# A change to a kernel

A Trainium2 kernel in raw Bass. Each change is traced through the code before it is run; then its result is given, and at the end why.

## The inputs

From the reference program:

~~~python
kernel_name = 'mk_seq_preln_d1_jaxref_r4_d8db09'
~~~

The reference program's inputs, by name, type and shape:

~~~text
L0_attn_x: float32 [8, 1024, 512]
L0_attn_W_to_kv: float32 [128, 512]
L0_attn_W_compress: float32 [64, 128]
L0_attn_ln_gamma: float32 [64]
L0_attn_ln_beta: float32 [64]
L0_attn_W_q_comp: float32 [64, 64]
L0_attn_W_kv_comp: float32 [128, 64]
L0_attn_W_comp2lat: float32 [128, 64]
L0_attn_W_out_res: float32 [512, 128]
L0_attn_b_out_res: float32 [512]
L0_ffn_W1: float32 [2048, 512]
L0_ffn_W2: float32 [512, 2048]
L0_ffn_W3: float32 [2048, 512]
~~~

## The kernel

This version passes the check below. Parts that the changes do not touch are left out, as marked.

~~~python
from contextlib import ExitStack
import numpy as np
import concourse.bass as bass
from concourse import mybir
F32 = mybir.dt.float32
F32R = mybir.dt.float32r
F16 = mybir.dt.float16
BF16 = mybir.dt.bfloat16
I32 = mybir.dt.int32
ALU = mybir.AluOpType
ACT = mybir.ActivationFunctionType
AX = mybir.AxisListType
NC = 16
NH = 16
EPS = 1e-5
WTK, WCT, WQ, WK, WV, WCL, WOR, GB, BIAS, NSM = 0, 512, 576, 640, 704, 832, 896, 1408, 1410, 1922
HAD, IDN, IDD, MSK, NCST = 0, 128, 256, 320, 576
class Program:
    ENG = ("tensor", "vector", "scalar", "gpsimd", "sync")
    def __init__(self, nc, ctx):
        self.nc, self.ctx = nc, ctx
        self.queue = {e: [] for e in self.ENG}
        self.sems, self.count = {}, {}
    def sem(self, name):
        if name not in self.sems:
            self.sems[name] = self.ctx.enter_context(self.nc.semaphore(name))
            self.count[name] = 0
        return self.sems[name]
    def put(self, eng, fn, waits, sem, by=1):
        self.sem(sem)
        self.count[sem] += by
        self.queue[eng].append((fn, [w for w in waits if w is not None], sem, by))
        return sem, self.count[sem]
    def play(self, eng_name, eng):
        seen = {}
        for fn, waits, sem, by in self.queue[eng_name]:
            for s, v in waits:
                if seen.get(s, 0) < v:
                    eng.wait_ge(self.sems[s], v)
                    seen[s] = v
            fn(eng).then_inc(self.sems[sem], by)
def build_kernel(nc, x, xT, w13, w2, small, cst, tab, out):
    with ExitStack() as ctx:
        P = Program(nc, ctx)
        def sb(name, shape, dt):
            return ctx.enter_context(nc.sbuf_tensor(name, shape, dt))
        WA = sb("WA", [128, NH * 2048], F16)
        W2 = sb("W2s", [128, NH, 2, 512], F16)
# ... lines 49 to 51 left out
        hd = sb("hd", [128, 512], F32)
# ... lines 53 to 55 left out
        Q = sb("Q", [128, 512], F32R)
        Kh = sb("Kh", [128, 1024], F32R)
        Kl = sb("Kl", [128, 1024], F32R)
        V = sb("V", [128, 8, 128], F16)
        xraw = sb("xraw", [128, 2, 512], F32)
        xh = sb("xh", [128, 512], F32R)
        xl = sb("xl", [128, 512], F32R)
        VT = sb("VT", [128, 512], F32R)
        xs = sb("xs", [128, 512], F32)
        xnp = sb("xnp", [128, 2, 512], F16)
        PB = sb("PB", [128, 1024], F32)
        Ph = sb("Ph", [128, 1024], F16)
        Pl = sb("Pl", [128, 1024], F16)
        PT = sb("PT", [128, 2, 1024], F16)
        oh = sb("oh", [128, 128], F32R)
        ol = sb("ol", [128, 128], F32R)
        Mh = sb("Mh", [128, 512], F32R)
        Ml = sb("Ml", [128, 512], F32R)
        bb = sb("bb", [128, 512], F32)
        Wc = sb("Wc", [128, 4, 128], F32R)
        Wph = sb("Wph", [128, 4, 128], F32R)
        Wpl = sb("Wpl", [128, 4, 128], F32R)
        cs = sb("cst_s", [128, NCST], F32)
        id16 = sb("id16", [128, 128], F16)
        raw = sb("raw", [128, 2, 1024], F32)
        nhad = sb("nhad", [128, 128], F32)
        st = sb("st", [128, 160], F32)
        sti = sb("sti", [128, 160], I32)
        afs = sb("afs", [128, 80], F32)
        pbias = sb("pbias", [128, 4], F32)
        xTc = xs
        rows = W2[:, :, :, :].rearrange("p a b c -> p (a b c)").bitcast(F32).rearrange("p (h c) -> p h c", h=8)
        wsm = xnT[1][:, :, :, :].rearrange("p a b c -> p (a b c)").bitcast(F32)
        wn = xnT[1][:, :, :, :].rearrange("p a b c -> p (a b c)")
        Fw = WA[:, :].bitcast(F32)
        F0, F1 = Fw[:, 0:8192], Fw[:, 8192:16384]
        XY = ctx.enter_context(nc.psum_tensor("XY", [128, 1024], F32))
        PG = ctx.enter_context(nc.psum_tensor("PG", [128, 512], F32))
        PU = ctx.enter_context(nc.psum_tensor("PU", [128, 512], F32))
        PD = ctx.enter_context(nc.psum_tensor("PD", [128, 4, 512], F32))
        X, Y = XY[:, 0:512], XY[:, 512:1024]
        X16, Y16 = X.bitcast(F16), Y.bitcast(F16)
        had, idn = cs[:, HAD:HAD + 128], cs[:, IDN:IDN + 128]
        idd, msk = cs[:, IDD:IDD + 64], cs[:, MSK:MSK + 256]
        gam, bet = wsm[:, GB:GB + 1], wsm[:, GB + 1:GB + 2]
        def mm(parts, waits, sem="pe"):
            def go(e):
                for o, l, r, a, z in parts:
                    last = e.matmul(o, l, r, start=a, stop=z)
                return last
            return P.put("tensor", go, waits, sem)
        def tr(parts, ident, waits, sem="pe"):
            def go(e):
                for o, i in parts:
                    last = e.transpose(o, i, ident)
                return last
            return P.put("tensor", go, waits, sem)
        def act(o, i, func, waits, sem="act", **kw):
            return P.put("scalar", lambda e: e.activation(o, i, func, **kw), waits, sem)
        def tt(o, a, b, op, waits, sem="dve", eng="vector"):
            return P.put(eng, lambda e: e.tensor_tensor(o, a, b, op), waits, sem)
        def ts(o, a, s1, s2, op0, op1, waits, sem="dve"):
            if op1 is None:
                return P.put("vector", lambda e: e.tensor_scalar(o, a, s1, None, op0), waits, sem)
            return P.put("vector", lambda e: e.tensor_scalar(o, a, s1, s2, op0, op1), waits, sem)
        def stt(o, a, s, b, op0, op1, waits, sem="dve"):
            return P.put("vector", lambda e: e.scalar_tensor_tensor(o, a, s, b, op0, op1), waits, sem)
        def red(o, i, op, waits, sem="dve", **kw):
            return P.put("vector", lambda e: e.tensor_reduce(o, i, AX.X, op, **kw), waits, sem)
        def dma(o, i, waits, sem):
            return P.put("sync", lambda e: e.dma_start(o, i), waits, sem, 16)
        def rsqrt(v, y, t, ti, waits):
            k = ts(ti, v.bitcast(I32), 1, None, ALU.logical_shift_right, None, waits)
# ... lines 129 to 131 left out
            for _ in range(3):
                if one:
                    k = ts(t, y, y, v, ALU.mult, ALU.mult, [k, kv])
                    k = ts(y, t, 1.5, y, ALU.add, ALU.mult, [k])
                else:
                    k = tt(t, y, y, ALU.mult, [k])
                    k = tt(t, t, v, ALU.mult, [k, kv])
                    k = stt(y, t, 1.5, y, ALU.add, ALU.mult, [k])
            return k
        T = {}
        T["Xfree"] = T["Yfree"] = None
        def load_x(n):
            for t in range(4):
                r = (n % 2) * 4 + t
                w = [T["store", n - 2, t]] if n >= 2 else ([T["mx", NH - 1]] if n else [])
                T["x", n, t] = dma(ring[:, r, :], x[(n * 4 + t) * 128:(n * 4 + t + 1) * 128, :], w, f"d_x{r}")
        def xsrc(n, k):
            return (sil, hd)[k - 2][:, :] if n == 0 and k >= 2 else xraw[:, k % 2, :]
        def load_xT(n, k):
            if n == 0:
                T["xT", n, k] = dma(xsrc(n, k), xT[n, :, k, :], [], f"d_xT{k}")
                return
            w = [T["xl", n, k - 2] if k >= 2 else T["xl", n - 1, k + 2 if n > 1 else k]]
            T["xT", n, k] = dma(xraw[:, k % 2, :], xT[n, :, k, :], w, f"d_xT{k % 2}")
        k_sm = dma(wsm[:, 0:NSM], small, [], "d_small")
        for q in range(4):
            load_xT(0, q)
        k_cst = dma(cs[:, :], cst, [], "d_cst")
        for q in range(4):
            T["w2", q] = dma(F1[:, q * 2048:(q + 1) * 2048], w2[:, q * 2048:(q + 1) * 2048], [], f"d_w2{q}")
            if q == 1:
                load_x(0)
                k_tab = [dma(t[:, :], tab[i], [], f"d_tab{i}") for i, t in enumerate((cosT, sinT))]
        k_i16 = act(id16[:, :], idn, ACT.Copy, [k_cst])
        k_nh = act(nhad[:, :], had, ACT.Copy, [k_cst], scale=-1.0)
        R = ring[:, 4:8, :].rearrange("p a b -> p (a b)")
        G, U = PG[:, :], PU[:, :]
        def small_c():
            m1, m2 = st[:, 0:1], st[:, 1:2]
            k1 = red(m1, wsm[:, WTK:WTK + 512], ALU.add, [k_sm])
            k2 = red(m2, wsm[:, WCT:WCT + 64], ALU.add, [k_sm])
            k1 = ts(m1, m1, 1.0 / 512, None, ALU.mult, None, [k1])
            k2 = ts(m2, m2, 1.0 / 64, None, ALU.mult, None, [k2])
            kt = ts(R[:, 0:512], wsm[:, WTK:WTK + 512], m1, None, ALU.subtract, None, [k1])
            kc = ts(R[:, 512:576], wsm[:, WCT:WCT + 64], m2, None, ALU.subtract, None, [k2])
            T["km"] = mm([(G[:, k * 64:(k + 1) * 64], R[:, k * 128:(k + 1) * 128], R[:, 512:576], True, True)
                          for k in range(4)], [kt, kc])
        def small_c2():
            km, xv = T["km"], G[:, 0:256].rearrange("p (k c) -> p k c", k=4)
            kh = act(Wc[:, :, 0:64], xv, ACT.Copy, [km])
            T["Wc"] = tt(Wc[:, :, 64:128], xv, Wc[:, :, 0:64].bitcast(F32), ALU.subtract, [kh])
        def small_p():
            wf = R[:, 576:1088].rearrange("p (i c) -> p i c", i=4)
            wg = R[:, 1088:1600].rearrange("p (i c) -> p i c", i=4)
            for i, base in ((0, WQ), (2, WK)):
                src = wsm[:, base:base + 64]
                for h in range(2):
                    ts(wf[:, i, h * 64:h * 64 + 64], src, 1.0, None, ALU.mult, None, [k_sm])
                    ts(wf[:, i + 1, h * 64:h * 64 + 32], src[:, 32:64], -1.0, None, ALU.mult, None, [k_sm])
                    k = ts(wf[:, i + 1, h * 64 + 32:h * 64 + 64], src[:, 0:32], 1.0, None, ALU.mult, None, [k_sm])
            kb = mm([(U[:, i:i + 1], wf[0:64, i, :], bet[0:64, :], True, True) for i in range(4)], [k])
            T["pbias"] = P.put("vector", lambda e: e.tensor_copy(pbias[:, :], U[:, 0:4]), [kb], "dve")
            kg = ts(wg, wf, gam, None, ALU.mult, None, [k])
            kh = act(Wph[:, :, :], wg, ACT.Copy, [kg])
            T["Wp"] = tt(Wpl[:, :, :], wg, Wph[:, :, :].bitcast(F32), ALU.subtract, [kh])
        def small_m():
            ka = tt(R[:, 0:512], wsm[:, WTK:WTK + 512], wsm[:, WOR:WOR + 512], ALU.add, [k_sm, T["km"]])
            k1 = mm([(U[0:64, :], wsm[:, WCL:WCL + 64], R[:, 0:512], True, True)], [ka, T["pbias"]])
            kt = act(R[0:64, 1088:1600], U[0:64, :], ACT.Copy, [k1, T["Wp"]])
            k2 = mm([(G, wsm[0:64, WV:WV + 128], R[0:64, 1088:1600], True, True)], [kt, T["Wc"]])
            kM = act(R[:, 0:512], G, ACT.Copy, [k2, k1])
            T["m2"] = kM, kt
        def small_m2():
            kM, kt = T["m2"]
            kb = mm([(U, bet[0:64, :].broadcast_to([64, 128]), R[0:64, 0:512], True, True)], [kM, kt])
            kg = ts(R[:, 576:1088], R[:, 0:512], gam, None, ALU.mult, None, [kM])
            kh = act(Mh[:, :], R[:, 576:1088], ACT.Copy, [kg])
            T["bb"] = tt(bb[:, :], U, wsm[:, BIAS:BIAS + 512], ALU.add, [kb])
            T["M"] = tt(Ml[:, :], R[:, 576:1088], Mh[:, :].bitcast(F32), ALU.subtract, [kh])
        def attention(n):
            c, first = n % 2, n == 0
            pos = c * 512
            def stats():
                if n:
                    load_x(n)
            def xstats(ts_):
# ... lines 218 to 222 left out
                for t in ts_:
                    r = (n % 2) * 4 + t
                    k = P.put("vector", lambda e, t=t: e.bn_aggr(st[:, 32 + 2 * t:34 + 2 * t], st[:, 8 + 6 * t:14 + 6 * t]),
                              [T["xs1", n, t]], "dve")
                T["xst", n] = k
                if n:
                    bias(ts_)
            def bias(ts_):
                for t in ts_:
                    r = (n % 2) * 4 + t
                    T["xb", n, t] = tt(ring[:, r, :], ring[:, r, :], bb[:, :], ALU.add,
                                       [T["xs1", n, t], T["bb"]], "pool", "gpsimd")
            def conv(k):
                def go():
                    w = [T["xT", n, k], T["cp", n, k - 1] if k else T.get(("cp", n - 1, 3))]
                    T["xh", n, k] = act(xh[:, :], xsrc(n, k), ACT.Copy, w)
                    T["xl", n, k] = tt(xl[:, :], xsrc(n, k), xh[:, :].bitcast(F32), ALU.subtract,
                                       [T["xh", n, k], w[1]])
                    if n and k < 2:
                        load_xT(n, k + 2)
                return go
            def cproj(k):
                def go():
                    T["cp", n, k] = mm([(X, Wc[:, k, :], xh[:, :], k == 0, False),
                                        (X, Wc[:, k, :], xl[:, :], False, k == 3)],
                                       [T["xl", n, k], T["Wc"]] + ([T.pop("Xfree")] if k == 0 else []))
                return go
            def latent():
                T["cT"] = act(xTc[:, :], X, ACT.Copy, [T["cp", n, 3], T.get("xsfree")])
                T["Xfree"] = T["cT"]
            def latent2():
                T["ct"] = mm([(Y[:, t * 64:t * 64 + 64], xTc[:, t * 128:(t + 1) * 128], idd, True, True)
                              for t in range(4)], [T["cT"], T.pop("Yfree"), k_cst])
                c0 = PB[:, 0:256]
                T["c0"] = T["Yfree"] = act(c0, Y[:, 0:256], ACT.Copy, [T["ct"], T.get("PBfree"), T.get("Ph")])
            def squares():
                c0, c1 = PB[:, 0:256], PB[:, 256:512]
                k = tt(c1, c0, c0, ALU.mult, [T["c0"], T.get("PBfree")])
                T["sq"] = red(st[:, 40:44], c1.rearrange("p (t c) -> p t c", t=4), ALU.add, [k])
            def norm1():
# ... lines 263 to 275 left out
            def vT():
                k = tr([(X16[:, t * 128:(t + 1) * 128], V[:, 4 * c + t, :]) for t in range(4)], id16[:, :],
                       [T["V", n], T.pop("Xfree"), k_i16])
                T["VT"] = act(VT[:, :], X16[:, 0:512], ACT.Copy, [k, T.get("VTfree")], scale=1.0 / 256)
                T["Xfree"] = T["VT"]
            def proj(i):
                def go():
                    T["pj", i] = mm([(X, Wph[:, i, :], VT[:, :], True, False), (X, Wpl[:, i, :], VT[:, :], False, True),
                                     (Y, Wph[:, i + 1, :], VT[:, :], True, False), (Y, Wpl[:, i + 1, :], VT[:, :], False, True)],
                                    [T["VT"], T.pop("Xfree"), T.pop("Yfree"), T["Wp"]])
                    T["VTfree"] = T["pj", i]
                    a, b = PB[:, 0:512], PB[:, 512:1024]
                    ka = stt(a, X, pbias[:, i:i + 1], cosT[:, pos:pos + 512], ALU.add, ALU.mult,
                             [T["pj", i], T["V", n], T.get("rope"), T["pbias"], k_tab[0]])
                    T["Xfree"] = ka
                    kb = stt(b, Y, pbias[:, i + 1:i + 2], sinT[:, pos:pos + 512], ALU.add, ALU.mult,
                             [T["pj", i], T.get("rope"), T.get("PBfree"), k_tab[1]])
                    T["Yfree"] = kb
                    k = tt(a, a, b, ALU.add, [ka, kb])
                    if i == 0:
                        kq = act(Q[:, :], a, ACT.Copy, [k, T.get("Qfree")])
                        T["Q"] = tt(Q[64:128, :], a[64:128, :], Q[64:128, :].bitcast(F32), ALU.subtract, [kq])
                    else:
                        kk = act(Kh[:, pos:pos + 512], a, ACT.Copy, [k, T.get("Qfree")])
                        T["K"] = tt(Kl[:, pos:pos + 512], a, Kh[:, pos:pos + 512].bitcast(F32), ALU.subtract, [kk])
                    T["rope"] = T["Q"] if i == 0 else T["K"]
                return go
            def tile(ti):
                t, ns = ti % 4, ti + 1
                W = max(256, ns * 128)
# ... lines 306 to 323 left out
                def exps():
# ... lines 325 to 331 left out
                    for a in range(0, w, 512):
                        z = min(w, a + 512)
                        T["Ph", a] = T["Ph"] = act(Ph[:, a:z], PB[:, a:z], ACT.Copy, [k, T.get("Tlast")], scale=4096.0)
                def low():
                    w = ns * 128
                    for a in range(0, w, 512):
                        z = min(w, a + 512)
                        T["Pl", a] = T["Pl"] = stt(Pl[:, a:z], PB[:, a:z], 4096.0, Ph[:, a:z], ALU.mult, ALU.subtract,
                                                   [T["Ph", a], T.get("Tlast")])
                    T["PBfree"] = T["Pl"]
                    k = ts(rinv, rsum, float(2 ** 20), None, ALU.mult, None, [T["exp", ti % 2], T.get(("x2", ti % 2))])
                    T["rinv", ti % 2] = P.put("vector", lambda e: e.reciprocal(rinv, rinv), [k], "dve")
                def trans(g):
                    s0, s1 = 4 * g, min(ns, 4 * g + 4)
                    m = s1 - s0
                    k = tr([(Y16[:, (h * m + s) * 128:(h * m + s + 1) * 128], (Ph, Pl)[h][:, (s0 + s) * 128:(s0 + s + 1) * 128])
                            for h in range(2) for s in range(m)], id16[:, :], [T["Pl", 512 * g], T.pop("Yfree")])
                    T["Tlast"] = k
                    k = act(PT[:, g, 0:2 * m * 128], Y16[:, 0:2 * m * 128], ACT.Copy, [k, T.get(("PVg", g))])
                    T["Yfree"] = T["PT", g] = k
# ... lines 352 to 377 left out
                def xtr():
                    T["XT"] = k = tr([(X16[:, (h * 4 + j) * 128:(h * 4 + j + 1) * 128], xnp[:, h, j * 128:(j + 1) * 128])
                                      for h in range(2) for j in range(4)], id16[:, :], [T["xn16"], T.pop("Xfree")])
                    k = act(xnT[n % 2][:, :, :, t * 128:(t + 1) * 128], X16.rearrange("p (h j c) -> p h j c", h=2, j=4),
                            ACT.Copy, [k, T.get(("Uend", n - 2))] + ([T["wt", NH - 1]] if n == 1 else []))
                    T["Xfree"] = T["xn", n, t] = k
# ... lines 384 to 407 left out
        def col0(t, i):
            return st[:, 64 + 4 * t + i:65 + 4 * t + i]
        def scores0(t):
            W, s = max(256, t * 128 + 128), PD[:, t, :]
            q = Q[:, t * 128:(t + 1) * 128]
            T["Qfree"] = k = mm([(s[:, 0:W], q, Kh[:, 0:W], True, False), (s[:, 0:W], q, Kl[:, 0:W], False, True)],
                                [T["Q"], T["K"]])
            d = s[:, t * 128:(t + 1) * 128]
            T["sc0", t] = tt(d, d, msk[:, 0:128], ALU.add, [k])
        def max0(t):
            k = red(col0(t, 1), PD[:, t, 0:t * 128 + 128], ALU.max, [T["sc0", t]])
            T["max0", t] = ts(col0(t, 0), col0(t, 1), -0.125, None, ALU.mult, None, [k])
        def exp0(t):
            w = t * 128 + 128
            T["exp0", t] = P.put("scalar", lambda e: e.activation(
                E0[t], PD[:, t, 0:w], ACT.Exp, bias=col0(t, 0), scale=0.125, accum_out=col0(t, 1)), [T["max0", t], T["rope"]], "act")
        def high0(t):
            T["Ph0", t] = act(H0[t], E0[t], ACT.Copy, [T["exp0", t]], scale=4096.0)
        def low0(t):
            T["Pl0", t] = T["PBfree"] = T["Pl"] = stt(L0[t], E0[t], 4096.0, H0[t], ALU.mult, ALU.subtract, [T["Ph0", t]])
            k = ts(col0(t, 2), col0(t, 1), float(2 ** 20), None, ALU.mult, None, [T["exp0", t]])
            T["rinv0", t] = P.put("vector", lambda e: e.reciprocal(col0(t, 2), col0(t, 2)), [k], "dve")
        def trans0(t):
            m, g, name = t + 1, t % 2, "XY"[t % 2] + "free"
            b = (X16, Y16)[t % 2]
            T["Tlast"] = T["tr0", t] = k = tr([(b[:, (h * m + s) * 128:(h * m + s + 1) * 128], (H0, L0)[h][t][:, s * 128:(s + 1) * 128])
                                               for h in range(2) for s in range(m)], id16[:, :], [T["Pl0", t], T.pop(name)])
            T["PT0", t] = T[name] = act(PT[:, g, 0:2 * m * 128], b[:, 0:2 * m * 128], ACT.Copy, [k, T.get(("PVg", g))])
        def pv0(t):
            m, g, b = t + 1, t % 2, PD[:, t, 0:128]
            parts = [(b, V[:, s, :], PT[:, g, (h * m + s) * 128:(h * m + s + 1) * 128], (s, h) == (0, 0), (s, h) == (m - 1, 1))
                     for s in range(m) for h in range(2)]
            T["PVg", g] = T["PVlast"] = k = mm(parts, [T["PT0", t], T["exp0", t]])
            k = P.put("vector", lambda e: e.tensor_copy(oh[:, :], b), [k, T.get("opm")], "dve")
            T["o"] = tt(ol[:, :], b, oh[:, :].bitcast(F32), ALU.subtract, [k])
        def outp0(t):
            b, xt = PD[:, t, :], ring[:, t, :]
            T["opm"] = k = mm([(b, oh[:, :], Mh[:, :], True, False), (b, oh[:, :], Ml[:, :], False, False),
                               (b, ol[:, :], Mh[:, :], False, True)], [T["o"], T["M"]])
            k = stt(xt, b, col0(t, 2), xt, ALU.mult, ALU.add, [k, T["rinv0", t], T["xb", 0, t]])
            T["x2", t % 2] = k
            T["bn0", t] = P.put("vector", lambda e: e.bn_stats(st[:, 8 + 6 * t:14 + 6 * t], xt), [k], "dve")
        def norm0():
            for t in range(4):
                k = P.put("vector", lambda e, t=t: e.bn_aggr(st[:, 32 + 2 * t:34 + 2 * t], st[:, 8 + 6 * t:14 + 6 * t]),
                          [T["bn0", t]], "dve")
            var = st[:, 32:40].rearrange("p (t c) -> p t c", t=4)[:, :, 1]
            k = ts(st[:, 80:84], var, EPS, None, ALU.add, None, [k])
            k = rsqrt(st[:, 80:84], st[:, 84:88], st[:, 88:92], sti[:, 4:8], [k])
            T["rs0"] = ts(st[:, 84:88], st[:, 84:88], 1024.0, None, ALU.mult, None, [k])
        def xnorm0(t):
            g = t % 2
            f = (xs, hd)[g][:, :]
            p = (xnp[:, :, :], s16.rearrange("p (h c) -> p h c", h=2))[g]
            k = ts(f, ring[:, t, :], st[:, 32 + 2 * t:33 + 2 * t], st[:, 84 + t:85 + t], ALU.subtract, ALU.mult,
                   [T["rs0"], T["xn0", t - 2] if t > 1 else T["ct"]])
            free = T["XT0", t - 2] if t > 1 else T["tr0", 3]
            k = T["xh16"] = act(p[:, 0, :], f, ACT.Copy, [k, free])
            T["xn0", t] = T["xsfree"] = tt(p[:, 1, :], f, p[:, 0, :], ALU.subtract, [k, free])
        def xtr0(t):
            g, name = t % 2, "XY"[t % 2] + "free"
            b = (X16, Y16)[g]
            p = (xnp[:, :, :], s16.rearrange("p (h c) -> p h c", h=2))[g]
            T["XT"] = T["XT0", t] = k = tr([(b[:, (h * 4 + j) * 128:(h * 4 + j + 1) * 128], p[:, h, j * 128:(j + 1) * 128])
                                            for h in range(2) for j in range(4)], id16[:, :], [T["xn0", t], T.pop(name)])
            o, i = xnT[0][:, :, :, t * 128:(t + 1) * 128], b.rearrange("p (h j c) -> p h j c", h=2, j=4)
            if g:
                k = P.put("vector", lambda e: e.tensor_copy(o, i), [k], "dve")
            else:
                k = act(o, i, ACT.Copy, [k])
            T[name] = T["xn", 0, t] = k
        def butterfly(q, s, op):
            eng, sem = ("gpsimd", "pool") if q == 3 else ("vector", "dve")
            a, b = F1[:, q * 2048:(q + 1) * 2048], F0[:, q * 2048:(q + 1) * 2048]
            src, dst = ((a, b), (b, a))[s]
            pat = "p (g two n) -> p two g n" if s == 0 else "p (two g n) -> p two g n"
            u, v = src.rearrange(pat, two=2, n=512), dst.rearrange(pat, two=2, n=512)
            w = [T["w2", q]] if s == 0 else [T["bf", q, 0, 0], T["bf", q, 0, 1]]
            T["bf", q, s, op] = tt(v[:, op], u[:, 0], u[:, 1], (ALU.add, ALU.subtract)[op], w, sem, eng)
        def butterfly3(g, half, op):
            eng, sem = ("gpsimd", "pool") if g and half else ("vector", "dve")
            o = g * 4096 + half * 1024
            w = [T["bf", 2 * g + i, 1, j] for i in range(2) for j in range(2)]
            T["b3", g, half, op] = tt(F0[:, o + 2048 * op:o + 2048 * op + 1024], F1[:, o:o + 1024], F1[:, o + 2048:o + 3072],
                                      (ALU.add, ALU.subtract)[op], w, sem, eng)
        def nload(h):
            T["nl", h] = dma(rows[:, h % 8, :], w13[:, h, :], [T["nm", h - 8]] if h >= 8 else [], f"d_n{h % 8}")
        def norms(h):
            for w in range(2):
                junk = hT[:, h % 2, w, :].bitcast(BF16)
                c = 96 + w * 16 + h
                T["nm", h] = P.put("scalar", lambda e, w=w, junk=junk, c=c: e.activation(
                    junk, rows[:, h % 8, w * 512:(w + 1) * 512], ACT.Square, accum_out=st[:, c:c + 1]),
                    [T["nl", h], T.get(("nm", h - 2))], "act")
            if h < 8:
                nload(h + 8)
        def scales():
            n2, e, s = st[:, 96:128], sti[:, 16:48], sti[:, 48:80]
            k = ts(n2, n2, 1e-30, 1e30, ALU.max, ALU.min, [T["nm", NH - 1]])
            k = ts(e, n2.bitcast(I32), 23, None, ALU.logical_shift_right, None, [k])
            k = ts(e, e, 1.0, None, ALU.add, None, [k])
            ke = ts(e, e, 1, None, ALU.logical_shift_right, None, [k])
            def power(dst, src, mul, add, waits):
                k = ts(s[:, 0:src.shape[1]], src, mul, add, ALU.mult, ALU.add, waits)
                return ts(dst.bitcast(I32), s[:, 0:src.shape[1]], 23, None, ALU.logical_shift_left, None, [k])
            k = power(st[:, 128:160], e, -1.0, 204.0, [ke])
            k = power(afs[:, 0:16], e[:, 0:16], 1.0, 40.0, [k])
            k = power(afs[:, 16:32], e[:, 0:16], -1.0, 172.0, [k])
            k = tt(e[:, 0:16], e[:, 0:16], e[:, 16:32], ALU.add, [k])
            k = power(afs[:, 32:48], e[:, 0:16], 1.0, -5.0, [k])
            T["sc"] = ts(afs[:, 32:48], afs[:, 32:48], float(np.float32(1.0 / np.sqrt(2048))), None, ALU.mult, None, [k])
        def fwht(j):
            b = (PG, PU)[j % 2]
            lo, hi = j % 8, j // 8
            parts = [(b[:, :], (had, nhad[:, :])[hi & q], F0[:, (8 * q + lo) * 512:(8 * q + lo + 1) * 512],
                      q == 0, q == 1) for q in range(2)]
            T["fm", j] = k = mm(parts, [T["b3", g, i, o] for g in range(2) for i in range(2) for o in range(2)] + [T.get(("fe", j - 2)), k_nh, T["bb"], T["M"]])
            T["fe", j] = k = act(F1[:, j * 512:(j + 1) * 512], b[:, :], ACT.Copy, [k])
            junk = ring[:, 4 + j % 2, :]
            T["mx", j] = P.put("scalar", lambda e: e.activation(junk, F1[:, j * 512:(j + 1) * 512], ACT.Square,
                                                               accum_out=afs[:, 48 + j:49 + j]), [k, T.get(("mx", j - 2)), T["bb"], T["M"]], "act")
        def scale2():
            g, e_ = st[:, 4:5], sti[:, 12:13]
            k = tt(afs[:, 48:64], afs[:, 48:64], afs[:, 32:48], ALU.mult, [T["mx", NH - 1], T["sc"]])
            k = tt(afs[:, 48:64], afs[:, 48:64], afs[:, 32:48], ALU.mult, [k])
            k = red(g, afs[:, 48:64], ALU.max, [k])
            k = P.put("gpsimd", lambda e: e.partition_all_reduce(st[:, 5:6], g, 128, bass.bass_isa.ReduceOp.max), [k], "pool")
            k = ts(st[:, 5:6], st[:, 5:6], 1e-30, 1e30, ALU.max, ALU.min, [k])
            k = ts(e_, st[:, 5:6].bitcast(I32), 23, None, ALU.logical_shift_right, None, [k])
            k = ts(e_, e_, 1.0, None, ALU.add, None, [k])
            k = ts(e_, e_, 1, None, ALU.logical_shift_right, None, [k])
            k = ts(sti[:, 13:14], e_, -1.0, 205.0, ALU.mult, ALU.add, [k])
            k = ts(afs[:, 64:65].bitcast(I32), sti[:, 13:14], 23, None, ALU.logical_shift_left, None, [k])
            k = ts(sti[:, 14:15], e_, 1.0, 49.0, ALU.mult, ALU.add, [k])
            ts(afs[:, 65:66].bitcast(I32), sti[:, 14:15], 23, None, ALU.logical_shift_left, None, [k])
            T["s2"] = ts(afs[:, 32:48], afs[:, 32:48], afs[:, 64:65], None, ALU.mult, None, [k])
        def split2(j):
            f = F1[:, j * 512:(j + 1) * 512]
            k = act(W2[:, j, 0, :], f, ACT.Copy, [T["s2"]], scale=afs[:, 32 + j:33 + j])
            T["W2", j] = stt(W2[:, j, 1, :], f, afs[:, 32 + j:33 + j], W2[:, j, 0, :], ALU.mult, ALU.subtract, [k])
        def wload(h):
            T["wl", h] = dma(raw[:, h % 2, :], w13[:, h, :], [T["wn", h - 2]] if h >= 2 else [], f"d_w{h % 2}")
        def wsplit(h):
            b = h % 2
            for w in range(2):
                r = raw[:, b, w * 512:(w + 1) * 512]
                d = wn[:, b * 2048 + w * 1024:b * 2048 + (w + 1) * 1024]
                s1 = st[:, 128 + w * 16 + h:129 + w * 16 + h]
                k = act(d[:, 0:512], r, ACT.Copy, [T["wl", h], T["sc"], T["bb"], T["M"], T["Wp"], T.get(("wt", h - 2))], scale=s1)
                T["wn", h] = stt(d[:, 512:1024], r, s1, d[:, 0:512], ALU.mult, ALU.subtract, [k, T.get(("wt", h - 2))])
        def wtrans(h, w):
            b = h % 2
            free = T["fm", NH - 1] if h < 8 else T["W2", 2 * h - 15]
            T["wt", h] = k = tr([(Y16[:, i * 128:(i + 1) * 128], wn[:, b * 2048 + w * 1024 + i * 128:b * 2048 + w * 1024 + (i + 1) * 128])
                                 for i in range(8)], id16[:, :], [T["wn", h], T.pop("Yfree"), k_i16])
            d = WA[:, h * 2048 + w * 1024:h * 2048 + (w + 1) * 1024]
            if w:
                k = act(d, Y16, ACT.Copy, [k, free])
            else:
                k = P.put("vector", lambda e: e.tensor_copy(d, Y16), [k, free], "dve")
            T["Yfree"] = T["wp", h, w] = k
        def product(bank, n, h, w, waits, sem):
            base = h * 2048 + w * 1024
            parts = []
            for k in range(4):
                wh = WA[:, base + k * 128:base + (k + 1) * 128]
                wl = WA[:, base + 512 + k * 128:base + 512 + (k + 1) * 128]
                xa, xb_ = xnT[n % 2][:, 0, k, :], xnT[n % 2][:, 1, k, :]
                parts += [(bank[:, :], wh, xa, k == 0, False), (bank[:, :], wh, xb_, False, False),
                          (bank[:, :], wl, xa, False, k == 3)]
            return mm(parts, waits, sem)
        def gate(n, h):
            w = [T["xn", n, t] for t in range(4)] + ([T["wp", h, 0]] if n == 0 else [])
            T["G"] = product(PG, n, h, 0, w + [T.get("silu"), T["fe", NH - 2]], "g")
        def silu(h):
            T["silu"] = act(sil[:, :], PG[:, :], ACT.Silu, [T["G"], T.get("hd")], "silu", scale=afs[:, h:h + 1])
        def up(n, h):
            b = h % 2
            T["U"] = product(PU, n, h, 1, [T.get("hd"), T["fe", NH - 1]] + ([T["wp", h, 1]] if n == 0 else []), "u")
            if h == NH - 1:
                T["Uend", n] = T["U"]
            T["hd"] = stt(hd[:, :], PU[:, :], afs[:, 16 + h:17 + h], sil[:, :], ALU.mult, ALU.mult,
                          [T["U"], T["silu"], T.get("hi"), T.get(("lo", 1 - b))], "hd")
        def halves(h):
            b = h % 2
            T["hi"] = act(hT[:, b, 0, :], hd[:, :], ACT.Copy, [T["hd"], T.get(("D", b))], "hi")
            T["lo", b] = tt(hT[:, b, 1, :], hd[:, :], hT[:, b, 0, :], ALU.subtract, [T["hi"], T.get(("D", b))], "lo")
        def down(n, h):
            b = h % 2
            parts = []
            for t in range(4):
                a, z = hT[:, b, 0, t * 128:(t + 1) * 128], hT[:, b, 1, t * 128:(t + 1) * 128]
                parts += [(PD[:, t, :], a, W2[:, h, 0, :], h == 0, False), (PD[:, t, :], a, W2[:, h, 1, :], False, False),
                          (PD[:, t, :], z, W2[:, h, 0, :], False, h == NH - 1)]
            w = [T["lo", b]] + ([T["W2", h]] if n == 0 else []) + ([T["ev", n - 1]] if n and h == 0 else [])
            T["D", b] = mm(parts, w, "d")
        def finish(n):
            for t in range(4):
                r = (n % 2) * 4 + t
                T["ev", n] = stt(ring[:, r, :], PD[:, t, :], afs[:, 65:66], ring[:, r, :], ALU.mult, ALU.add,
                                 [T["D", (NH - 1) % 2]], "ev")
                T["store", n, t] = dma(out[(n * 4 + t) * 128:(n * 4 + t + 1) * 128, :], ring[:, r, :], [T["ev", n]], f"d_o{r}")
        A = attention(0)
        low = [lambda a=(q, s, op): butterfly(*a) for q in (0, 1, 2) for s in range(2) for op in range(2)]
        low += [lambda a=a: butterfly3(*a) for a in ((0, 0, 0), (0, 0, 1), (0, 1, 0), (0, 1, 1), (1, 0, 0), (1, 0, 1))]
        sq = [lambda h=h: norms(h) for h in range(NH)]
        fw = [lambda j=j: fwht(j) for j in range(NH)]
        def some(jobs, count):
            for _ in range(min(count, len(jobs))):
                jobs.pop(0)()
        for h in range(8):
            nload(h)
        for h in range(2):
            wload(h)
        for s_ in range(2):
            for op in range(2):
                butterfly(3, s_, op)
        A["conv0"]()
        small_c()
        small_p()
        small_c2()
        for k in range(4):
            A[f"cproj{k}"]()
            if k < 3:
                A[f"conv{k + 1}"]()
        some(low, 2)
        A["latent"]()
        A["latent2"]()
        some(low, 2)
        A["xstats"](range(4))
        A["squares"]()
        A["norm1"]()
        small_m()
        some(low, 4)
        A["vT"]()
        some(sq, 4)
        A["projK"]()
        small_m2()
        A["projQ"]()
        A["bias"](range(4))
        some(low, 4)
        for op in range(2):
            butterfly3(1, 1, op)
        some(sq, 4)
        for t in range(4):
            scores0(t)
            max0(t)
        some(low, 3)
        for t in range(4):
            exp0(t)
        for t in range(4):
            high0(t)
            low0(t)
        some(low, 3)
        some(sq, 2)
        for t in range(4):
            trans0(t)
            some(fw, 1)
            if t:
                pv0(t - 1)
                outp0(t - 1)
            some(sq, 1)
        pv0(3)
        outp0(3)
        some(fw, 2)
        some(sq, 1)
        norm0()
        some(fw, 2)
        some(sq, 9)
        for t in range(5):
            if t < 4:
                xnorm0(t)
            if t:
                xtr0(t - 1)
            some(fw, 2)
        scales()
        some(fw, 9)
        wsplit(0)
        scale2()
        wtrans(0, 0)
        split2(0)
        wtrans(0, 1)
        wsplit(1)
        split2(1)
        wload(2)
        wload(3)
        wtrans(1, 0)
        wtrans(1, 1)
        assert not low + sq + fw
        load_xT(1, 0)
        load_xT(1, 1)
        for n in range(NC):
            plan = attention(n + 1) if n + 1 < NC else []
            if n + 2 < NC:
                plan.append((40, lambda: (load_xT(n + 2, 0), load_xT(n + 2, 1))))
# ... lines 703 to 716 left out
            def fill():
                nonlocal slot
                while plan and plan[0][0] <= slot:
                    plan.pop(0)[1]()
                slot += 1
# ... lines 722 to 740 left out
        @block.sync
        def _(eng):
            P.play("sync", eng)
            for s, v in ends:
                eng.wait_ge(P.sems[s], v)
        @block.tensor
        def _(eng):
            P.play("tensor", eng)
        @block.vector
        def _(eng):
            P.play("vector", eng)
        @block.scalar
        def _(eng):
            P.play("scalar", eng)
        @block.gpsimd
        def _(eng):
            P.play("gpsimd", eng)
def constants():
    i = np.arange(128)
    bits = np.array([bin(v).count("1") for v in range(128)])
    had = np.where(bits[i[:, None] & i[None, :]] % 2, -1.0, 1.0)
    two = np.concatenate([np.eye(64), np.eye(64)], 0)
    mask = np.where(np.arange(256)[None, :] <= i[:, None], 0.0, -1e30)
    cst = np.concatenate([had, np.eye(128), two, mask], 1).astype(np.float32)
    inv = np.float32(1) / (10000.0 ** (np.arange(0, 64, 2) / 64)).astype(np.float32)
    ang = (np.arange(1024, dtype=np.float32)[:, None] * inv[None, :]).T.astype(np.float64)
    ang = np.concatenate([ang] * 4, 0)
    return cst, np.stack([np.cos(ang), np.sin(ang)]).astype(np.float32)
def kernel(L0_attn_x, L0_attn_W_to_kv, L0_attn_W_compress, L0_attn_ln_gamma, L0_attn_ln_beta, L0_attn_W_q_comp,
# ... lines 770 to 774 left out
    xT = x.reshape(NC, 512, 4, 128).transpose(0, 3, 2, 1)
# ... lines 776 to 790 left out
    aps = {k: nc.dram_tensor(k, v.shape, mybir.dt.from_np(v.dtype), kind="ExternalInput").ap() for k, v in arrays.items()}
    out = nc.dram_tensor("out", (NC * 512, 512), F32, kind="ExternalOutput").ap()
# ... lines 793 to 796 left out
~~~

## The check

Each version is built for the chip and then run in the instruction-level simulator with its race detector on. The run must end, and the outputs must be finite and agree with the reference within bounds. A version can fail by a data race, a semaphore race, a deadlock, NaN or inf, wrong values, a read of memory that it has not written, or a refusal by the build. The simulator fills memory that was never written with NaN and refuses most reads of bytes that still belong to an earlier tile.

## Change 1, to the kernel above

~~~diff
--- before.py
+++ after.py
@@ -78,7 +78,6 @@
         cs = sb("cst_s", [128, NCST], F32)
         id16 = sb("id16", [128, 128], F16)
         raw = sb("raw", [128, 2, 1024], F32)
-        nhad = sb("nhad", [128, 128], F32)
         st = sb("st", [128, 160], F32)
         sti = sb("sti", [128, 160], I32)
         afs = sb("afs", [128, 80], F32)
@@ -157,13 +156,11 @@
         for q in range(4):
             load_xT(0, q)
         k_cst = dma(cs[:, :], cst, [], "d_cst")
-        for q in range(4):
+        for q in (3, 0, 2, 1):
             T["w2", q] = dma(F1[:, q * 2048:(q + 1) * 2048], w2[:, q * 2048:(q + 1) * 2048], [], f"d_w2{q}")
-            if q == 1:
+            if q == 0:
                 load_x(0)
                 k_tab = [dma(t[:, :], tab[i], [], f"d_tab{i}") for i, t in enumerate((cosT, sinT))]
-        k_i16 = act(id16[:, :], idn, ACT.Copy, [k_cst])
-        k_nh = act(nhad[:, :], had, ACT.Copy, [k_cst], scale=-1.0)
         R = ring[:, 4:8, :].rearrange("p a b -> p (a b)")
         G, U = PG[:, :], PU[:, :]
         def small_c():
@@ -180,6 +177,8 @@
             km, xv = T["km"], G[:, 0:256].rearrange("p (k c) -> p k c", k=4)
             kh = act(Wc[:, :, 0:64], xv, ACT.Copy, [km])
             T["Wc"] = tt(Wc[:, :, 64:128], xv, Wc[:, :, 0:64].bitcast(F32), ALU.subtract, [kh])
+        def small_i():
+            return act(id16[:, :], idn, ACT.Copy, [k_cst])
         def small_p():
             wf = R[:, 576:1088].rearrange("p (i c) -> p i c", i=4)
             wg = R[:, 1088:1600].rearrange("p (i c) -> p i c", i=4)
@@ -232,19 +231,21 @@
                     r = (n % 2) * 4 + t
                     T["xb", n, t] = tt(ring[:, r, :], ring[:, r, :], bb[:, :], ALU.add,
                                        [T["xs1", n, t], T["bb"]], "pool", "gpsimd")
+            def xparts(k):
+                return (Kh[:, 512:1024], Kl[:, 512:1024]) if first and k % 2 else (xh[:, :], xl[:, :])
             def conv(k):
                 def go():
-                    w = [T["xT", n, k], T["cp", n, k - 1] if k else T.get(("cp", n - 1, 3))]
-                    T["xh", n, k] = act(xh[:, :], xsrc(n, k), ACT.Copy, w)
-                    T["xl", n, k] = tt(xl[:, :], xsrc(n, k), xh[:, :].bitcast(F32), ALU.subtract,
-                                       [T["xh", n, k], w[1]])
+                    h, l = xparts(k)
+                    free = T.get(("cp", n, k - 2)) if first else T["cp", n, k - 1] if k else T["cp", n - 1, 3]
+                    T["xh", n, k] = act(h, xsrc(n, k), ACT.Copy, [T["xT", n, k], free])
+                    T["xl", n, k] = tt(l, xsrc(n, k), h.bitcast(F32), ALU.subtract, [T["xh", n, k], free])
                     if n and k < 2:
                         load_xT(n, k + 2)
                 return go
             def cproj(k):
                 def go():
-                    T["cp", n, k] = mm([(X, Wc[:, k, :], xh[:, :], k == 0, False),
-                                        (X, Wc[:, k, :], xl[:, :], False, k == 3)],
+                    T["cp", n, k] = mm([(X, Wc[:, k, :], xparts(k)[0], k == 0, False),
+                                        (X, Wc[:, k, :], xparts(k)[1], False, k == 3)],
                                        [T["xl", n, k], T["Wc"]] + ([T.pop("Xfree")] if k == 0 else []))
                 return go
             def latent():
@@ -433,17 +434,20 @@
             T["Tlast"] = T["tr0", t] = k = tr([(b[:, (h * m + s) * 128:(h * m + s + 1) * 128], (H0, L0)[h][t][:, s * 128:(s + 1) * 128])
                                                for h in range(2) for s in range(m)], id16[:, :], [T["Pl0", t], T.pop(name)])
             T["PT0", t] = T[name] = act(PT[:, g, 0:2 * m * 128], b[:, 0:2 * m * 128], ACT.Copy, [k, T.get(("PVg", g))])
+        O0 = ((oh[:, :], ol[:, :]), (VT[:, 0:128], VT[:, 128:256]))
         def pv0(t):
             m, g, b = t + 1, t % 2, PD[:, t, 0:128]
+            h, l = O0[g]
             parts = [(b, V[:, s, :], PT[:, g, (h * m + s) * 128:(h * m + s + 1) * 128], (s, h) == (0, 0), (s, h) == (m - 1, 1))
                      for s in range(m) for h in range(2)]
             T["PVg", g] = T["PVlast"] = k = mm(parts, [T["PT0", t], T["exp0", t]])
-            k = P.put("vector", lambda e: e.tensor_copy(oh[:, :], b), [k, T.get("opm")], "dve")
-            T["o"] = tt(ol[:, :], b, oh[:, :].bitcast(F32), ALU.subtract, [k])
+            k = P.put("vector", lambda e: e.tensor_copy(h, b), [k, T.get(("op0", t - 2)), T["VTfree"]], "dve")
+            T["o", t] = tt(l, b, h.bitcast(F32), ALU.subtract, [k])
         def outp0(t):
             b, xt = PD[:, t, :], ring[:, t, :]
-            T["opm"] = k = mm([(b, oh[:, :], Mh[:, :], True, False), (b, oh[:, :], Ml[:, :], False, False),
-                               (b, ol[:, :], Mh[:, :], False, True)], [T["o"], T["M"]])
+            h, l = O0[t % 2]
+            T["opm"] = T["op0", t] = k = mm([(b, h, Mh[:, :], True, False), (b, h, Ml[:, :], False, False),
+                                             (b, l, Mh[:, :], False, True)], [T["o", t], T["M"]])
             k = stt(xt, b, col0(t, 2), xt, ALU.mult, ALU.add, [k, T["rinv0", t], T["xb", 0, t]])
             T["x2", t % 2] = k
             T["bn0", t] = P.put("vector", lambda e: e.bn_stats(st[:, 8 + 6 * t:14 + 6 * t], xt), [k], "dve")
@@ -477,7 +481,7 @@
                 k = act(o, i, ACT.Copy, [k])
             T[name] = T["xn", 0, t] = k
         def butterfly(q, s, op):
-            eng, sem = ("gpsimd", "pool") if q == 3 else ("vector", "dve")
+            eng, sem = ("gpsimd", "pool") if q > 1 else ("vector", "dve")
             a, b = F1[:, q * 2048:(q + 1) * 2048], F0[:, q * 2048:(q + 1) * 2048]
             src, dst = ((a, b), (b, a))[s]
             pat = "p (g two n) -> p two g n" if s == 0 else "p (two g n) -> p two g n"
@@ -485,11 +489,17 @@
             w = [T["w2", q]] if s == 0 else [T["bf", q, 0, 0], T["bf", q, 0, 1]]
             T["bf", q, s, op] = tt(v[:, op], u[:, 0], u[:, 1], (ALU.add, ALU.subtract)[op], w, sem, eng)
         def butterfly3(g, half, op):
-            eng, sem = ("gpsimd", "pool") if g and half else ("vector", "dve")
+            eng, sem = ("gpsimd", "pool") if g else ("vector", "dve")
             o = g * 4096 + half * 1024
             w = [T["bf", 2 * g + i, 1, j] for i in range(2) for j in range(2)]
             T["b3", g, half, op] = tt(F0[:, o + 2048 * op:o + 2048 * op + 1024], F1[:, o:o + 1024], F1[:, o + 2048:o + 3072],
                                       (ALU.add, ALU.subtract)[op], w, sem, eng)
+        def butterfly4(i, op):
+            eng, sem = ("gpsimd", "pool") if i < 2 else ("vector", "dve")
+            o = i * 1024
+            w = [T["b3", g, i % 2, i // 2] for g in range(2)] + [T["b3", op, i % 2, j] for j in range(2)]
+            T["b4", i, op] = tt(F1[:, o + 4096 * op:o + 4096 * op + 1024], F0[:, o:o + 1024], F0[:, o + 4096:o + 5120],
+                                (ALU.add, ALU.subtract)[op], w, sem, eng)
         def nload(h):
             T["nl", h] = dma(rows[:, h % 8, :], w13[:, h, :], [T["nm", h - 8]] if h >= 8 else [], f"d_n{h % 8}")
         def norms(h):
@@ -518,10 +528,8 @@
             T["sc"] = ts(afs[:, 32:48], afs[:, 32:48], float(np.float32(1.0 / np.sqrt(2048))), None, ALU.mult, None, [k])
         def fwht(j):
             b = (PG, PU)[j % 2]
-            lo, hi = j % 8, j // 8
-            parts = [(b[:, :], (had, nhad[:, :])[hi & q], F0[:, (8 * q + lo) * 512:(8 * q + lo + 1) * 512],
-                      q == 0, q == 1) for q in range(2)]
-            T["fm", j] = k = mm(parts, [T["b3", g, i, o] for g in range(2) for i in range(2) for o in range(2)] + [T.get(("fe", j - 2)), k_nh, T["bb"], T["M"]])
+            T["fm", j] = k = mm([(b[:, :], had, F1[:, j * 512:(j + 1) * 512], True, True)],
+                                [T["b4", j % 8 // 2, j // 8], T.get(("fe", j - 2)), T["bb"], T["M"]])
             T["fe", j] = k = act(F1[:, j * 512:(j + 1) * 512], b[:, :], ACT.Copy, [k])
             junk = ring[:, 4 + j % 2, :]
             T["mx", j] = P.put("scalar", lambda e: e.activation(junk, F1[:, j * 512:(j + 1) * 512], ACT.Square,
@@ -557,14 +565,14 @@
                 T["wn", h] = stt(d[:, 512:1024], r, s1, d[:, 0:512], ALU.mult, ALU.subtract, [k, T.get(("wt", h - 2))])
         def wtrans(h, w):
             b = h % 2
-            free = T["fm", NH - 1] if h < 8 else T["W2", 2 * h - 15]
+            free = [T["b4", i, op] for i in range(4) for op in range(2)] if h < 8 else [T["W2", 2 * h - 15]]
             T["wt", h] = k = tr([(Y16[:, i * 128:(i + 1) * 128], wn[:, b * 2048 + w * 1024 + i * 128:b * 2048 + w * 1024 + (i + 1) * 128])
                                  for i in range(8)], id16[:, :], [T["wn", h], T.pop("Yfree"), k_i16])
             d = WA[:, h * 2048 + w * 1024:h * 2048 + (w + 1) * 1024]
             if w:
-                k = act(d, Y16, ACT.Copy, [k, free])
+                k = act(d, Y16, ACT.Copy, [k] + free)
             else:
-                k = P.put("vector", lambda e: e.tensor_copy(d, Y16), [k, free], "dve")
+                k = P.put("vector", lambda e: e.tensor_copy(d, Y16), [k] + free, "dve")
             T["Yfree"] = T["wp", h, w] = k
         def product(bank, n, h, w, waits, sem):
             base = h * 2048 + w * 1024
@@ -608,10 +616,11 @@
                                  [T["D", (NH - 1) % 2]], "ev")
                 T["store", n, t] = dma(out[(n * 4 + t) * 128:(n * 4 + t + 1) * 128, :], ring[:, r, :], [T["ev", n]], f"d_o{r}")
         A = attention(0)
-        low = [lambda a=(q, s, op): butterfly(*a) for q in (0, 1, 2) for s in range(2) for op in range(2)]
-        low += [lambda a=a: butterfly3(*a) for a in ((0, 0, 0), (0, 0, 1), (0, 1, 0), (0, 1, 1), (1, 0, 0), (1, 0, 1))]
+        low = [lambda a=(q, s, op): butterfly(*a) for q in (0, 1) for s in range(2) for op in range(2)]
+        low += [lambda a=(0, i, op): butterfly3(*a) for i in range(2) for op in range(2)]
+        low += [lambda a=(i, op): butterfly4(*a) for i in (2, 3) for op in range(2)]
         sq = [lambda h=h: norms(h) for h in range(NH)]
-        fw = [lambda j=j: fwht(j) for j in range(NH)]
+        fw = [lambda j=j: fwht(j) for j in (4, 5, 6, 7, 12, 13, 14, 15, 0, 1, 2, 3, 8, 9, 10, 11)]
         def some(jobs, count):
             for _ in range(min(count, len(jobs))):
                 jobs.pop(0)()
@@ -619,75 +628,85 @@
             nload(h)
         for h in range(2):
             wload(h)
-        for s_ in range(2):
-            for op in range(2):
-                butterfly(3, s_, op)
+        for q in (3, 2):
+            for s_ in range(2):
+                for op in range(2):
+                    butterfly(q, s_, op)
+        small_c()
         A["conv0"]()
-        small_c()
+        small_c2()
+        A["conv1"]()
+        A["cproj0"]()
+        A["conv2"]()
+        A["cproj1"]()
         small_p()
-        small_c2()
-        for k in range(4):
-            A[f"cproj{k}"]()
-            if k < 3:
-                A[f"conv{k + 1}"]()
-        some(low, 2)
+        A["conv3"]()
+        A["cproj2"]()
+        A["cproj3"]()
+        k_i16 = small_i()
         A["latent"]()
+        some(low, 1)
         A["latent2"]()
-        some(low, 2)
         A["xstats"](range(4))
         A["squares"]()
         A["norm1"]()
         small_m()
-        some(low, 4)
+        some(low, 3)
         A["vT"]()
         some(sq, 4)
         A["projK"]()
         small_m2()
+        some(low, 1)
         A["projQ"]()
+        for i in range(2):
+            for op in range(2):
+                butterfly3(1, i, op)
         A["bias"](range(4))
-        some(low, 4)
-        for op in range(2):
-            butterfly3(1, 1, op)
-        some(sq, 4)
+        some(sq, 3)
+        some(low, 3)
         for t in range(4):
             scores0(t)
             max0(t)
-        some(low, 3)
+        some(low, 4)
+        for i in range(2):
+            for op in range(2):
+                butterfly4(i, op)
+        some(low, 1)
         for t in range(4):
             exp0(t)
         for t in range(4):
             high0(t)
             low0(t)
-        some(low, 3)
-        some(sq, 2)
-        for t in range(4):
-            trans0(t)
-            some(fw, 1)
-            if t:
+        some(low, 2)
+        some(sq, 1)
+        for t in range(6):
+            if t < 4:
+                trans0(t)
+            if 0 < t < 5:
                 pv0(t - 1)
-                outp0(t - 1)
+            some(low, 1)
+            if t > 1:
+                outp0(t - 2)
             some(sq, 1)
-        pv0(3)
-        outp0(3)
-        some(fw, 2)
-        some(sq, 1)
         norm0()
-        some(fw, 2)
-        some(sq, 9)
+        some(low, 9)
         for t in range(5):
             if t < 4:
                 xnorm0(t)
             if t:
                 xtr0(t - 1)
             some(fw, 2)
+            some(sq, 1)
+        some(sq, 9)
         scales()
-        some(fw, 9)
         wsplit(0)
+        some(fw, 2)
+        wtrans(0, 0)
+        wtrans(0, 1)
+        some(fw, 4)
         scale2()
-        wtrans(0, 0)
+        wsplit(1)
         split2(0)
-        wtrans(0, 1)
-        wsplit(1)
         split2(1)
         wload(2)
         wload(3)
~~~

### Trace

1. The diff, hunk by hunk.
- `nhad` and its activation go. The `w2` loads run in the order 3, 0, 2, 1. `k_i16` moves into `small_i`.
- `conv`/`cproj` at n=0 use `Kh[:,512:1024]`, `Kl[:,512:1024]` for odd k.
- `pv0`/`outp0` alternate `oh/ol` with `VT[:,0:128]`, `VT[:,128:256]`, keyed `("op0", t)`.
- Butterfly stages move to gpsimd for q>1 and g=1. A new `butterfly4` goes F0 to F1.
- `fwht(j)` becomes one matmul of `had` on `F1[:, j*512..]` into PG or PU.
- `wtrans` waits on all `b4` instead of the last `fm`.
- The `fw` list is permuted to 4,5,6,7,12,13,14,15,0,1,2,3,8,9,10,11, and the driver order changes.

2. Names. `k_i16` is assigned by `k_i16 = small_i()` before `A["vT"]()`, its first use. `nhad` and `k_nh` have no printed use left. On PE, `had` is covered by the `k_cst` wait in `latent2`, which is emitted before any `fwht`.

3. conv at n=0. k=0 and k=2 use xh; k=2 waits `("cp",0,0)`, emitted by `cproj0` before `conv2`. k=1 and k=3 use the upper half of Kh; k=3 waits `("cp",0,1)`. `projK` at n=0 has pos=0 and writes columns 0 to 511 only, and `scores0` reads at most W=512. At n=1, `conv(0)` waits `T["cp", 0, 3]`, which follows every earlier cproj on PE. Closed.

4. Butterflies.
- `b3` with (g, half, op) writes F0 at `g*4096 + half*1024 + 2048*op`. `b4` with i reads F0 at i*1024 and i*1024+4096, so half=i%2 and op=i//2, which matches `T["b3", g, i % 2, i // 2]`.
- It writes F1 at `i*1024 + 4096*op`, read earlier by `b3[op, i%2, 0/1]`; those are waited too.
- Gpsimd instructions read only what their waits name, so the Trainium skill's GPSIMD page warning about cores not being ordered between consecutive instructions is met by the semaphore.
- Trips: `low` has 8+4+4=16 entries. Pops 1+3+1+3=8 finish the first two stages for q=0 and 1; the next 4 finish `b3(0,...)`; only then is `butterfly4(0,0)` called. No KeyError.

5. `wtrans` writes WA for h<8, which is F0. All F0 readers end with the eight `b4`, all in `free`. Closed by that list.

6. `pv0` with VT. `T["VTfree"]` is the projQ matmul, the last VT reader. `pv0(2)` waits `("op0",0)`, emitted at loop t=2 in `outp0(0)`, while `pv0(2)` comes at t=3. Closed.

7. `fwht` data. F1 at j*512 was written by `b4` with i=(j%8)//2 and op=j//8; the wait is `T["b4", j % 8 // 2, j // 8]`. It matches: for j=13, i=2 and op=1 give 2048+4096=6144, up to 7168, which contains 13*512=6656. The sum F0[lo] ± F0[8+lo] equals the old two-matmul form.

8. `fwht` banks. `b = (PG, PU)[j % 2]`, and reuse is guarded by `T.get(("fe", j - 2))`. Does the permuted order keep that guard meaningful? First trips: j=4 and 5 start; j=6 waits fe 4; j=7 waits fe 5. Then j=12 asks for `("fe", 10)`. That key is not yet in T, since 10 is near the end of the list. `T.get` returns None and `put` drops it. The PG user just before is j=6, whose `act(F1..., b)` reads PG.

9. Could some other PE wait order fm 12 after fe 6?
- The `some(fw, 2)` in the `range(5)` loop issues 4,5 at t=0, 6,7 at t=1 and 12,13 at t=2.
- Between fm 7 and fm 12 the PE queue holds `xtr0(1)`, which waits `T["xn0",1]` and `Yfree`.
- `xn0[1]` is a vector op after the ACT copy of `xnorm0(1)`, emitted at t=1 before fe 6. `Yfree` comes from `trans0(3)`, earlier still.
- Other fm 12 waits: `b4[2,1]` (vector, early), `bb`, `M`. fm 7 waits only fe 5.
- So no PE wait reaches fe 6's count on `act`. PE may write all of PG while ScalarE still reads it. The Trainium skill's PSUM page says such an access to one bank and quadrant is not arbitrated and raises a collision.

10. Same pattern onward. j=13 asks for fe 11 (absent), with fe 7 still reading PU. j=14 waits fe 12, and j=15 waits fe 13. j=0 asks for fe -2, j=1 for fe -1: none; the PG and PU readers are fe 14 and 15. j=8 asks for fe 6, which exists but is stale: the last PG user is j=2.

11. `scale2` waits `[T["mx", NH - 1], T["sc"]]`, that is mx 15. In the old order 15 was last; now 15 runs eighth, at t=3, and 8 to 11 are issued by `some(fw, 4)` just before `scale2()`. The vector multiply reads `afs[:, 48:64]`, where columns 56 to 59 come from mx 8 to 11 on ScalarE. The printed vector waits just ahead are from `wsplit(0)` and `wtrans(0,0)`, both emitted before those four. So this is a second unordered pair, possibly reading unwritten columns.

12. Counts: `fw` 10+2+4=16; `sq` 4+3+1+6+2 reaches 16; the assertion holds, and no cross-queue wait cycle appears in the printed order.

13. Weighing. Two missing orderings follow from permuting `fw` while index-based guards stayed. The PG reuse at fm 12 is met first; the `afs` read follows and is also a race, or a read of unwritten bytes. The pair in step 9 has no ordering on any schedule, so the forecast is a data race on a PSUM bank between the PE write and the ScalarE read.

Verdict before the run: it fails with a data race (chance of passing: 4 in 100).

### Result

The version failed with a data race.

~~~text
PsumBankConflict: PSUM bank conflict (core 0): PE WRITE(PG) and the earlier Activation READ(PG) both use PSUM bank 2, partitions 0-31, and nothing orders them: the earlier instruction is Activation instruction #65 and engine PE is only synchronized with Activation instructions through #63.
Prior Instruction I-20419 : ACT Activation wait:S[pe]>=33 out=[dt.float32@WA_set+11264:[[16384, 128], [1, 512]]] in=[dt.float32@PG_set:[[512, 128], [1, 512]], 0, 1, 0] func=ActivationFunctionType.Copy  update:S[act]++1
Current Instruction I-638 :  PE Matmult out=[dt.float32@PG_set:[[512, 128], [1, 512]]] in=[dt.float32@WA_set+14336:[[16384, 128], [1, 512]], dt.float32@cst_s_set:[[576, 128], [1, 128]]] start_tensor_calc=True stop_tensor_calc=True tile_size=(128, 128) tile_position=(0, 0)  update:S[pe]++1
~~~

## Trying a fix

Steps 8 and 9 found it: offsets 11264 and 14336 are F1 blocks 6 and 12, Activation #65 is fe 6, and PE knows only #63. Guards must follow issue order; renumbering keys by position also mends step 11 and the later guards ("mx", NH - 1), ("fe", NH - 2).

~~~diff
--- before.py
+++ after.py
@@ -527,12 +527,12 @@
             k = power(afs[:, 32:48], e[:, 0:16], 1.0, -5.0, [k])
             T["sc"] = ts(afs[:, 32:48], afs[:, 32:48], float(np.float32(1.0 / np.sqrt(2048))), None, ALU.mult, None, [k])
-        def fwht(j):
+        def fwht(i, j):
             b = (PG, PU)[j % 2]
-            T["fm", j] = k = mm([(b[:, :], had, F1[:, j * 512:(j + 1) * 512], True, True)],
-                                [T["b4", j % 8 // 2, j // 8], T.get(("fe", j - 2)), T["bb"], T["M"]])
-            T["fe", j] = k = act(F1[:, j * 512:(j + 1) * 512], b[:, :], ACT.Copy, [k])
+            T["fm", i] = k = mm([(b[:, :], had, F1[:, j * 512:(j + 1) * 512], True, True)],
+                                [T["b4", j % 8 // 2, j // 8], T.get(("fe", i - 2)), T["bb"], T["M"]])
+            T["fe", i] = k = act(F1[:, j * 512:(j + 1) * 512], b[:, :], ACT.Copy, [k])
             junk = ring[:, 4 + j % 2, :]
-            T["mx", j] = P.put("scalar", lambda e: e.activation(junk, F1[:, j * 512:(j + 1) * 512], ACT.Square,
-                                                               accum_out=afs[:, 48 + j:49 + j]), [k, T.get(("mx", j - 2)), T["bb"], T["M"]], "act")
+            T["mx", i] = P.put("scalar", lambda e: e.activation(junk, F1[:, j * 512:(j + 1) * 512], ACT.Square,
+                                                               accum_out=afs[:, 48 + j:49 + j]), [k, T.get(("mx", i - 2)), T["bb"], T["M"]], "act")
         def scale2():
             g, e_ = st[:, 4:5], sti[:, 12:13]
@@ -621,5 +621,5 @@
         low += [lambda a=(i, op): butterfly4(*a) for i in (2, 3) for op in range(2)]
         sq = [lambda h=h: norms(h) for h in range(NH)]
-        fw = [lambda j=j: fwht(j) for j in (4, 5, 6, 7, 12, 13, 14, 15, 0, 1, 2, 3, 8, 9, 10, 11)]
+        fw = [lambda i=i, j=j: fwht(i, j) for i, j in enumerate((4, 5, 6, 7, 12, 13, 14, 15, 0, 1, 2, 3, 8, 9, 10, 11))]
         def some(jobs, count):
             for _ in range(min(count, len(jobs))):
~~~

Position and j have the same parity throughout the list, so the job two positions back is the last user of the same bank and junk row. Block 12 now waits for block 6. Key 15 names the last issued job, block 11, so scale2 and load_x wait for every mx; up waits for key 15 and gate for key 14, the last readers of their banks. No new wait points forward. The remaining risk is a second fault among the moved jobs or left-out lines. Chance of passing: 85 in 100.

The patched version passed the check.

The run confirms that the patched version passes; it was not run on a chip. The patch cures the fault: `("fe", i - 2)` makes block 12 wait for block 6's read, giving up that unsafe overlap and keeping the change's order. The renumbered keys also serve `scale2`, `load_x`, `gate` and `up`; no run tested those effects alone. The bank still goes by `j % 2`, so another list must keep each position's parity.

## Why change 1 failed

The deciding rule is the message's, and also that of the Trainium skill's PSUM page: two engines on one bank and quadrant must be ordered. Before the change `fw` ascended in j, so `j - 2` named the bank's last reader. A chip would be exposed too: that page says an overlapping TensorE write and ScalarE read raises an error and can return wrong data (not run).

The trace in hindsight. The forecast was right; steps 8 and 9 decided it. Step 10's later pairs (fm 13 with fe 7, fm 0 with fe 14, fm 8 with fe 2) were not reached, since the first conflict stopped the check. Step 11's second fault, `scale2` waiting on `T["mx", NH - 1]`, was likewise not reached. The trace left the same stale index in `load_x`, `gate` and `up` unexamined.

To carry over. When a change permutes a job list, recheck every guard keyed by job index (`j - 2`, `NH - 1`) against the new order, and note that a `T.get` on a key not yet made silently drops the wait.
